# A change to a kernel

A Trainium2 kernel in raw Bass. Each change is traced through the code before it is run; then its result is given, and at the end why.

## The inputs

From the reference program:

~~~python
kernel_name = 'mk_gnn_resnorm_d4_gnn_r32_5c7e2c'
~~~

The reference program's inputs, by name, type and shape:

~~~text
x: float32 [3125, 96]
src: int32 [103125]
dst: int32 [103125]
edge_attr_96: float32 [103125, 96]
edge_weight: float32 [103125]
L0_gnn_weight: float32 [96, 96]
L0_gnn_bias: float32 [96]
L1_gnn_W1: float32 [96, 96]
L1_gnn_b1: float32 [96]
L1_gnn_W2: float32 [96, 96]
L1_gnn_b2: float32 [96]
L1_gnn_W3: float32 [96, 96]
L1_gnn_b3: float32 [96]
L2_gnn_W1: float32 [96, 96]
L2_gnn_b1: float32 [96]
L2_gnn_W2: float32 [96, 96]
L2_gnn_b2: float32 [96]
L2_gnn_gn1_w: float32 [96]
L2_gnn_gn1_b: float32 [96]
L2_gnn_gn1_a: float32 [96]
L2_gnn_gn2_w: float32 [96]
L2_gnn_gn2_b: float32 [96]
L2_gnn_gn2_a: float32 [96]
L3_gnn_Wq: float32 [96, 96]
L3_gnn_bq: float32 [96]
L3_gnn_Wk: float32 [96, 96]
L3_gnn_bk: float32 [96]
L3_gnn_We: float32 [96, 96]
L3_gnn_be: float32 [96]
L3_gnn_Wv: float32 [96, 96]
L3_gnn_bv: float32 [96]
~~~

## The kernel

This version passes the check below. Parts that the changes do not touch are left out, as marked.

~~~python
from contextlib import ExitStack
import numpy as np
import concourse.bass as bass
from concourse import mybir
F32 = mybir.dt.float32
BF16 = mybir.dt.bfloat16
I32 = mybir.dt.int32
ALU = mybir.AluOpType
ACT = mybir.ActivationFunctionType
AX = mybir.AxisListType
P = 128
HALF_P = P // 2
N = 3125
D = 96
# ... lines 15 to 17 left out
NT = -(-N // P)
NPAD = NT * P
LAST = N - (NT - 1) * P
COLS = 3136
BANK = 512
NB = -(-N // BANK)
BLOCKS = [(b * BANK, min(N, (b + 1) * BANK)) for b in range(NB)]
HALF = (NB // 2) * BANK
PB = 5
G = 8
NG = -(-E // (P * G))
ET = NG * G
EPAD = ET * P
DUMP = NPAD * COLS
# ... lines 32 to 36 left out
LANES = N // NT
# ... lines 38 to 43 left out
QPARTS = 3
Q_LANES = QPARTS * SPAN_Q
NQ = ET // Q4
SLOTS = 8
ROUNDS = NQ // SLOTS
ROWW = D + HEADS
# ... lines 50 to 56 left out
class Phase:
    def __init__(self, nc, stack, name):
        self.nc, self.stack, self.name, self.sems = nc, stack, name, []
# ... lines 60 to 63 left out
    def sb(self, name, shape, dt=F32):
        return self.stack.enter_context(self.nc.sbuf_tensor(f"{self.name}_{name}", shape, dt))
    def ps(self, name, shape):
        return self.stack.enter_context(self.nc.psum_tensor(f"{self.name}_{name}", shape, F32))
    def sem(self, name):
        self.sems.append(self.nc.alloc_semaphore(f"{self.name}_{name}"))
        return self.sems[-1]
# ... lines 71 to 90 left out
def build_adjacency(nc, key, dst_i, w_cols, src_flat, dst_flat, key_dram, dstf_dram, adj):
    ctx = ExitStack()
    with ctx:
        mem = Phase(nc, ctx, "build_adjacency")
        zero = mem.sb("zero", [P, COLS])
        w = mem.sb("w", [P, ET])
        rest = mem.sb("rest", [P, ET])
# ... lines 98 to 106 left out
        before = mem.sb("before", [P, P], BF16)
# ... lines 108 to 116 left out
        loaded = mem.sem("loaded")
# ... lines 118 to 121 left out
        consts_ready = mem.sem("consts_ready")
# ... lines 123 to 131 left out
        def _(sp):
# ... lines 133 to 138 left out
            def load(g, s):
                keys = key_dram[bass.ds(g * (G * P), G * P)].partition_broadcast(P)
                sp.dma_start(keyrow[:, s, :], keys).then_inc(row_landed[s], 16)
# ... lines 142 to 150 left out
        def _(act):
            act.wait_ge(zero_ready, 1)
            zeros = zero[:, :].unsqueeze(1).broadcast_to((P, 2, COLS))
            rows = adj[0:DUMP, :].rearrange("(t p c) two -> t p (c two)", p=P, c=COLS)
# ... lines 155 to 297 left out
def first_pass(nc, x_nm, adj, adj_count, adj_weight, x, agg):
    ctx = ExitStack()
    with ctx:
        mem = Phase(nc, ctx, "first_pass")
# ... lines 302 to 308 left out
        acc = mem.ps("acc", [P, NB * BANK])
        loaded = mem.sem("loaded")
# ... lines 311 to 319 left out
        rows = adj[0:DUMP, :].rearrange("(t p c) two -> t p c two", p=P, c=COLS)
# ... lines 321 to 323 left out
        def _(sp):
            sp.dma_start(x[:], x_nm).then_inc(loaded, 16)
            def load(t, s):
                sp.dma_start(pair[:, s], rows[bass.ds(t, 1)].squeeze(0)).then_inc(pair_landed[s], 16)
# ... lines 328 to 380 left out
        def _(dve):
# ... lines 382 to 405 left out
                for s in range(2):
                    scale(2 * i + s, s, i)
# ... lines 408 to 414 stand in the diff
        counts = mem.sb("counts", [P, NT, P], BF16)
        hot_lo = [mem.sb(f"hot_lo{s}", [P, 4, G, P], BF16) for s in range(2)]
# ... lines 417 to 438 left out
        rest_ready = mem.sem("rest_ready")
        piece_ready = mem.sem("piece_ready")
# ... lines 441 to 445 left out
        parts_ready = mem.sem("parts_ready")
        multiplied = mem.sem("multiplied")
# ... lines 448 to 453 stand in the diff
        tails_clear = mem.sem("tails_clear")
        overlap_clear = mem.sem("overlap_clear")
        folded = mem.sem("folded")
        odeg_ps = mem.sem("odeg_ps")
        odeg_ready = mem.sem("odeg_ready")
# ... lines 459 to 464 stand in the diff
            body(0, range(2, 4))
            for r in range(1, apart):
                body(r, range(4))
            if apart < LAST_ROUND:
                with eng.Fori(apart, LAST_ROUND) as r:
                    body(r, range(4))
# ... lines 471 to 476 stand in the diff
        def _(sp):
            sp.dma_start(x[0:LANES], x_lanes).then_inc(x_loaded, 16)
            for b in range(NT - 1):
                sp.wait_ge(block_done, b + 1)
# ... lines 481 to 495 stand in the diff
            nc.gpsimd.memset(nought[:], 0.0).then_inc(noughts_ready, 1)
            nc.gpsimd.memset(noughts[:], 0.0).then_inc(noughts_ready, 1)
            pool.wait_ge(hi_f_ready, 1)
            nc.gpsimd.memset(strip[:, :, :, slot(1)], 0.0).then_inc(strip_clear, 1)
            nc.gpsimd.memset(strip[:, :, :, slot(2).start:RING + REACH], 0.0).then_inc(strip_clear, 1)
            def clear(b, table, columns, done):
                nc.gpsimd.memset(strip[:, table, :, slot(b)][:, :, columns], 0.0).then_inc(done, 1)
            head, tail = slice(0, REACH), slice(REACH, LANES)
            for b in range(NT - 2):
                if b % SLOTS_B == 0:
                    pool.wait_ge(folded, b // SLOTS_B + 1)
                    nc.gpsimd.memset(strip[:, :, :, RING:RING + REACH], 0.0).then_inc(overlap_clear, 1)
                pool.wait_ge(converted, b + 1)
                clear(b, 0, head, heads_clear)
                pool.wait_ge(weights_stored[b % SLOTS_B], 16 * (b // SLOTS_B + 1))
# ... lines 511 to 516 stand in the diff
            nc.scalar.activation(lane_of[:], iota_i[:, 0:LANES + 1], ACT.Copy).then_inc(rows_ready, 1)
            act.wait_ge(rest_ready, 1)
            nc.scalar.activation(piece[:], parts[:, 2, :], ACT.Copy).then_inc(piece_ready, 1)
# ... lines 520 to 522 left out
            nc.scalar.activation(hi[:], hi_f[:], ACT.Copy).then_inc(hi_ready, 1)
            act.wait_ge(piece_ready, 1)
            nc.scalar.activation(parts[:, 1, :], piece[:], ACT.Copy).then_inc(middle_ready, 1)
            nc.scalar.activation(middle2[:], piece[:].unsqueeze(2).broadcast_to((P, ET, 2)), ACT.Copy).then_inc(middle_ready, 1)
            act.wait_ge(middle_ready, 1)
            def convert(r, n):
                if n == 0:
                    act.wait_ge(block_done, r - 1)
                    if reaches(r, 3):
                        act.wait_ge(counts_stored, 16 * (r - 2))
                some = slice(n * NT // 5, (n + 1) * NT // 5)
                done = nc.scalar.activation(counts[:, some, 0:LANES], strip[:, 0, some, bass.ds((r + 2) % SLOTS_B * LANES, LANES)], ACT.Copy)
                if n == 4:
                    done.then_inc(converted, 1)
            def body(r, batches):
                for k in batches:
                    g, s = 4 * r - 2 + k, k % 2
                    act.wait_ge(lo_ready, g + 1)
                    for j in range(G):
                        for part in range(2 if j < BY_ACT else 1):
                            done = nc.scalar.activation(hot_lo[s][:, 1 + part, j, :], hot_lo[s][:, 0, j, :], ACT.Copy,
                                                        scale=parts[:, part, bass.ds(g * G + j, 1)])
                        if j % 2 == 1:
                            done.then_inc(parts_ready, 1)
                            u = 4 * k + j // 2
                            if u in CONVERT_AT and reaches(r, 2):
                                convert(r, CONVERT_AT.index(u))
# ... lines 550 to 557 stand in the diff
            for k in range(54):
                nc.tensor.matmul(ps_four[k % 2][:, 0, 0:NT * REACH], nought[:], noughts[:], start=True, stop=True)
            def spots(g):
                why = "the first node of the place of a tile in the reach of its four, cut off at its end"
                _, at = nc.values_load_multi_w_load_instructions(in_reach[0:1, bass.ds(G * g, G)], engines=(mybir.EngineType.PE,), min_val=0,
# ... lines 563 to 592 left out
        def _(dve):
# ... lines 594 to 615 left out
            def places(g, s, half):
                n, m = PLACES // 2, G // 2
                table = place2[:, bass.ds(g * G + half * m, m), :].unsqueeze(2).broadcast_to((P, m, n, 2))
                row = place_of[:].rearrange("p (a two) -> p a two", two=2).unsqueeze(1).broadcast_to((P, m, n, 2))
# ... lines 620 to 631 left out
            def columns(g, n):
# ... lines 633 to 703 left out
            rounds(dve, body, LAST_ROUND)
            dve.wait_ge(odeg_ps, 1)
            nc.vector.tensor_scalar(ci[:], ps_odeg[:, 0:NT], 1.0, None, ALU.max).then_inc(odeg_ready, 1)
            dve.wait_ge(added, NQ)
            fold(LAST_ROUND + 1)
            dve.wait_ge(folded, (LAST_ROUND - 1) // SLOTS_B + 1)
# ... lines 710 to 716 stand in the diff
    W_SLOTS, C_SLOTS = 4, 4
    CHUNKS = NT // PB
    D3 = 3 * D
# ... lines 720 to 747 stand in the diff
        pos = mem.sb("pos", [P, NT])
        st = mem.sb("st", [P, 6])
# ... lines 750 to 754 left out
        mean5 = mem.sb("mean5", [P, PB])
        dif5 = mem.sb("dif5", [P, PB])
# ... lines 757 to 779 stand in the diff
        dis_max = mem.sem("dis_max")
        dis_sqrt = mem.sem("dis_sqrt")
# ... lines 782 to 800 left out
        hT_ready = mem.sem("hT_ready")
# ... lines 802 to 812 left out
        none_ready = mem.sem("none_ready")
        q_high = mem.sem("q_high")
        q_rest = mem.sem("q_rest")
        q_middle = mem.sem("q_middle")
# ... lines 817 to 825 stand in the diff
            return w_tab[c // 2][0:L].rearrange("p t c -> p (t c)")[:, at:at + PB * D3].rearrange("p (j d) -> p j d", d=D3)
        def count_job(j):
            return j // NT not in WEIGHTED
# ... lines 829 to 832 left out
        def chunk(c):
            return slice(PB * c, PB * (c + 1))
        def nodes(b):
# ... lines 836 to 842 stand in the diff
                    if n >= C_SLOTS:
                        before = n - C_SLOTS if n - C_SLOTS < NT else n - C_SLOTS + 3 * NT
                        sp.wait_ge(acc_done, before + 1)
                    sp.dma_start(c_tab[s][:].rearrange("p t c -> p (t c)"), c_blocks[j % NT]).then_inc(c_landed[s], 16)
                else:
                    n, s = w_index(j), w_index(j) % W_SLOTS
# ... lines 849 to 870 stand in the diff
            sp.dma_start(q3_dram[N:N + P, :], none_b[:]).then_inc(tables_stored, 16)
            for c in range(CHUNKS):
# ... lines 873 to 875 left out
                area = slice(PB * L * c, PB * L * (c + 1))
                sp.dma_start(kv_dram[area, :].rearrange("(t p) c -> p t c", p=L), kvq(c)[:, :, 0:2 * D]).then_inc(tables_stored, 16)
                if c < CHUNKS - 1:
# ... lines 879 to 888 stand in the diff
                pool.wait_ge(kvq_read[1], hi // 2)
                whole, left = kvq(c)[:, :, 2 * D:D3], rest[0][0:L]
                if c > 0:
                    pool.wait_ge(q3_ready, c)
                nc.gpsimd.tensor_copy(g3[0:L, chunk(c), 0:D], whole).then_inc(q_high, 1)
                pool.wait_ge(q_high, c + 1)
                nc.gpsimd.tensor_tensor(left, whole, g3[0:L, chunk(c), 0:D], ALU.subtract).then_inc(q_rest, 1)
                pool.wait_ge(q_rest, c + 1)
                nc.gpsimd.tensor_copy(g3[0:L, chunk(c), D:2 * D], left).then_inc(q_middle, 1)
                pool.wait_ge(q_middle, c + 1)
                nc.gpsimd.tensor_tensor(g3[0:L, chunk(c), 2 * D:D3], left, g3[0:L, chunk(c), D:2 * D], ALU.subtract).then_inc(q3_ready, 1)
        @block.scalar
        def _(act):
            def split(n, source):
                nc.scalar.copy(g3[0:L, chunk(n % CHUNKS), 0:D], source).then_inc(piece_ready, 1)
            def split_on(n):
                act.wait_ge(rest_ready, n + 1)
                nc.scalar.copy(g3[0:L, chunk(n % CHUNKS), D:2 * D], rest[n % 2][0:L]).then_inc(piece_ready, 1)
            for n in range(CHUNKS):
# ... lines 908 to 918 stand in the diff
            def first_g(b):
                act.wait_ge(x_ready, b + 1)
                if b == 0:
                    act.wait_ge(dis_ready, 1)
                nc.scalar.activation(g[0][0:L, b, :], x[0:L, b, :], ACT.Copy, scale=dis[0:L, b:b + 1]).then_inc(g_ready, 1)
            def out_copies(c):
                for t in range(PB * c, PB * (c + 1)):
                    if t % 2 == 0:
                        act.wait_ge(kvq_ps, t + 1)
                        nc.scalar.copy(kvq(c)[:, t - PB * c, :], ps_out[t % len(ps_out)][0:L, 0:D3]).then_inc(kvq_read[0], 1)
            def xT_copy(c):
                act.wait_ge(out_turned, c + 1)
                at = PB * c * L
                nc.scalar.copy(xT[0:D, at:at + 4 * L], acc[0][0:D, 0:4 * L])
                nc.scalar.copy(xT[0:D, at + 4 * L:at + PB * L], prod[0][0:D, 0:L]).then_inc(xT_ready, 1)
# ... lines 934 to 941 stand in the diff
                    else:
                        act.wait_ge(h_turned, c_index(j) + 1)
                        nc.scalar.copy(aggT[j % 2][0:D], turn[j % 2][0:D, 0:L]).then_inc(agg_ready, 1)
# ... lines 945 to 955 stand in the diff
                                first_g(late)
                    elif k == 3:
                        act.wait_ge(var_ready, NT + b + 1)
                        nc.scalar.activation(sd[:], mv[:, 1:2], ACT.Sqrt, bias=eps[:, 0:1]).then_inc(sd_ready, 1)
                        act.wait_ge(x_turned, b + 1)
                        nc.scalar.copy(feat[1][:, nodes(b)], turn[j % 2][0:D, 0:L]).then_inc(feat_ready, 1)
                    elif k > 3:
                        act.wait_ge(prod_done, j + 1)
                        nc.scalar.copy(feat[k % 2][:, nodes(b)], prod[j % 2][0:D, 0:L]).then_inc(prod_copied, 1)
                if k > 3:
# ... lines 966 to 969 left out
                    def relu(c):
                        area = slice(c * PB * L, (c + 1) * PB * L)
# ... lines 972 to 995 left out
        def _(pe):
            def turned(j):
                if count_job(j):
# ... lines 999 to 1001 left out
                    nc.tensor.transpose(turn[j % 2][0:D, 0:L], h[j % 2][0:L, :], ident[0:L, 0:L]).then_inc(h_turned, 1)
# ... lines 1003 to 1009 stand in the diff
                        pe.wait_ge(prod_copied, j - 2 - 4 * NT + 1)
# ... lines 1011 to 1016 stand in the diff
                    rows_in = D + (k == 0)
                    nc.tensor.matmul(out[0:L, 0:D], aggT[j % 2][0:rows_in], wsb[k][:], start=True, stop=True).then_inc(prod_done, 1)
            def x_turn(j):
                if j // NT == 3:
# ... lines 1021 to 1024 left out
                    nc.tensor.transpose(turn[j % 2][0:D, 0:L], x[0:L, b, :], ident[0:L, 0:L]).then_inc(x_turned, 1)
            def main(j, t):
                k, b = divmod(j, NT)
                if k in WEIGHTED:
# ... lines 1029 to 1033 left out
                    return nc.tensor.matmul(acc[j % 2][0:D, 0:L], g[(k - 1) % 2][0:L, t, :], w_tab[s][0:L, t, :], start=t == 0, stop=t == NT - 1)
                s = c_index(j) % C_SLOTS
                if t == 0:
                    pe.wait_ge(c_landed[s], 16 * (c_index(j) // C_SLOTS + 1))
                if b == 0:
                    if k == 0 and t % PB == 0:
                        pe.wait_ge(g3_ready, t // PB + 1)
                    if k == 4:
# ... lines 1042 to 1049 stand in the diff
                    if count_job(j - 2):
                        pe.wait_ge(sums_read, c_index(j - 2) + 1)
                    else:
                        pe.wait_ge(agg_ready, j - 2 + 1)
                for t in range(NT):
# ... lines 1055 to 1071 stand in the diff
                            turned(j - 1)
                        if t == at[1 if count_job(j - 1) else 0]:
# ... lines 1074 to 1118 left out
        def _(dve):
            def column(a, b):
                return a[0:L, b:b + 1]
            def spread(a, c):
                return a[0:L, chunk(c)].unsqueeze(2).broadcast_to((L, PB, D))
            def split(n, source):
                dve.wait_ge(piece_ready, 2 * n + 1)
                nc.vector.tensor_tensor(rest[n % 2][0:L], source, g3[0:L, chunk(n % CHUNKS), 0:D], ALU.subtract).then_inc(rest_ready, 1)
            def split_on(n):
                dve.wait_ge(piece_ready, 2 * n + 2)
# ... lines 1129 to 1167 stand in the diff
                if c_index(j) >= 2:
# ... lines 1169 to 1175 stand in the diff
                else:
                    nc.vector.reduce_sum(h[j % 2][0:L], pieces, axis=AX.X).then_inc(sums_read, 1)
                    dve.drain()
                    dve.sem_inc(h_ready, 1)
# ... lines 1180 to 1191 left out
            def finish(j):
# ... lines 1193 to 1209 left out
                nc.vector.tensor_copy(g3[0:L, b, 0:D], x[0:L, b, :])
                dve.drain()
                nc.vector.tensor_tensor(z[0:L], x[0:L, b, :], g3[0:L, b, 0:D], ALU.subtract)
                dve.drain()
# ... lines 1214 to 1219 stand in the diff
                nc.vector.memset(pos[:], 1.0)
                dve.drain()
                nc.vector.tensor_scalar(pos[0:L], dis[0:L], 0.0, None, ALU.is_gt)
                nc.vector.tensor_scalar(dis[0:L], dis[0:L], 1e-30, None, ALU.max)
                dve.drain()
                dve.sem_inc(dis_max, 1)
# ... lines 1226 to 1256 left out
            def residual(i, c):
                area = slice(c * PB * L, (c + 1) * PB * L)
# ... lines 1259 to 1287 left out
            def out_copies(c):
                for t in range(PB * c, PB * (c + 1)):
                    if t % 2 == 1:
                        dve.wait_ge(kvq_ps, t + 1)
                        nc.vector.tensor_copy(kvq(c)[:, t - PB * c, :], ps_out[t % len(ps_out)][0:L, 0:D3]).then_inc(kvq_read[1], 1)
# ... lines 1293 to 1296 left out
            sums(0)
            for j in range(1, NT):
# ... lines 1299 to 1305 stand in the diff
                finish(j)
                dve.drain()
# ... lines 1308 to 1343 left out
def first_layer_out(nc, ws, biases, ident, adj_weight, x, agg, w_deg, eps):
    ctx = ExitStack()
    with ctx:
        mem = Phase(nc, ctx, "first_layer_out")
# ... lines 1348 to 1354 left out
        no_in = mem.sb("no_in", [P, NT])
        cj = mem.sb("cj", [P, NT])
# ... lines 1357 to 1359 left out
        acc = mem.ps("acc", [P, NB * BANK])
        small = mem.ps("small", [P, NT, 2])
        loaded = mem.sem("loaded")
# ... lines 1363 to 1371 left out
        cj_max = mem.sem("cj_max")
        cj_sqrt = mem.sem("cj_sqrt")
# ... lines 1374 to 1378 left out
        def _(sp):
# ... lines 1380 to 1383 left out
            rest = adj_weight[N - LAST:N, N - LAST:N]
# ... lines 1385 to 1452 left out
def convolutions(nc, adj_count, adj_weight, weights, rows, columns, ident, x, w_deg, eps):
    W_PASSES, C_PASSES = 3, 2
# ... lines 1455 to 1457 left out
    with ctx:
        mem = Phase(nc, ctx, "convolutions")
# ... lines 1460 to 1465 left out
        wsb = [mem.sb(f"cw{k}", [D, D]) for k in range(W_PASSES + C_PASSES)]
# ... lines 1467 to 1470 left out
        pos = mem.sb("pos", [P, NT])
# ... lines 1472 to 1474 left out
        gst = mem.sb("gst", [D, NB, 6])
        gmv = mem.sb("gmv", [D, 2])
        gs = mem.sb("gs", [D, 8])
        acc = mem.ps("acc2", [P, NB * BANK])
        loaded = mem.sem("loaded")
# ... lines 1480 to 1494 left out
        hT_ready = mem.sem("hT_ready")
# ... lines 1496 to 1500 left out
        PASSES = W_PASSES + C_PASSES
        tables = [adj_weight] * W_PASSES + [adj_count] * C_PASSES
        @block.sync
        def _(sp):
# ... lines 1505 to 1510 left out
            def load(k, i, j):
                tile = tables[k].rearrange("(t p) c -> t p c", p=P)[bass.ds(SLOTS * i + j, 1)].squeeze(0)
                sp.dma_start(table[:, j, 0:N], tile[:, 0:N]).then_inc(table_landed[j], 16)
# ... lines 1514 to 1697 left out
        mem = Phase(nc, ctx, "examine_edges")
# ... lines 1699 to 1854 left out
def attention_tables(nc, kvq_w, kvq_b, kv_dram, q_dram, ident, x):
    ctx = ExitStack()
    with ctx:
        mem = Phase(nc, ctx, "attention_tables")
# ... lines 1859 to 1862 left out
        acc = mem.ps("acc3", [P, 4 * BANK])
        loaded = mem.sem("loaded")
# ... lines 1865 to 1869 left out
        tables_stored = mem.sem("tables_stored")
# ... lines 1871 to 1918 left out
def attention_windowed(nc, attr_T, we, src_i, rel, minus_node, first_node, dstf_dram, kv_dram, q3_dram, ident, x, eps, out):
    BANKS = 3
    ctx = ExitStack()
    with ctx:
        mem = Phase(nc, ctx, "attention_windowed")
# ... lines 1924 to 1950 left out
        loaded = mem.sem("loaded")
# ... lines 1952 to 1975 left out
        L = LANES
# ... lines 1977 to 1980 left out
        def _(sp):
# ... lines 1982 to 1984 left out
            def load(i, s):
                q = SLOTS * i + s
                if reaches(q, SLOTS):
                    sp.wait_ge(far_ready, q - SLOTS + 1)
                    sp.wait_ge(eq_ready, q - SLOTS + 1)
                sp.dma_start(attr[0:D, s, :], attr_T[:, bass.ds(q * (Q4 * P), Q4 * P)]).then_inc(edges_landed[s], 16)
                sp.dma_start(drow[:, s, :], dstf_dram[bass.ds(q * (Q4 * P), Q4 * P)].partition_broadcast(Q_LANES)).then_inc(edges_landed[s], 16)
                at = sp.value_load(first_node[0:1, bass.ds(q, 1)], min_val=0, max_val=N)
                sp.dma_start(q_rows[:, s, :], q3_rows[bass.ds(at * QPARTS, Q_LANES), :]).then_inc(edges_landed[s], 16)
# ... lines 1994 to 2225 left out
def attention_general(nc, attr_T, we, src_i, dst_i, dstf_dram, kv_dram, q_dram, sums_dram, total):
    ctx = ExitStack()
    with ctx:
        mem = Phase(nc, ctx, "attention_general")
# ... lines 2230 to 2233 left out
        before = mem.sb("abefore", [P, P])
# ... lines 2235 to 2254 left out
        loaded = mem.sem("loaded")
        consts_ready = mem.sem("consts_ready")
# ... lines 2257 to 2274 left out
        def _(sp):
            sp.dma_start(wes[:], we).then_inc(loaded, 16)
            sp.wait_ge(attr_ones, 1)
            def load(q, s, first=False):
                if not first:
                    sp.wait_ge(prep_ready, q - 1)
                    sp.wait_ge(e_ready, q - 1)
                sp.dma_start(attr[0:D, s, :], attr_T[:, bass.ds(q * (Q4 * P), Q4 * P)]).then_inc(edges_landed[s], 16)
                sp.dma_start(drow[:, s, :], dstf_dram[bass.ds(q * (Q4 * P), Q4 * P)].partition_broadcast(P)).then_inc(edges_landed[s], 16)
# ... lines 2284 to 2449 left out
        mem = Phase(nc, ctx, "attention_out")
# ... lines 2451 to 2484 left out
def build(nc, a):
    def dram(name, shape):
        return nc.dram_tensor(name, shape, F32).ap()
# ... lines 2488 to 2492 left out
    kv_dram = dram("kv_dram", [NPAD, 2 * D])
    q_dram = dram("q_dram", [Q_ROWS, D])
    sums_dram = [dram(f"sums_dram{i}", [ACC_ROWS, ROWW]) for i in range(NACC)]
    q3_dram = nc.dram_tensor("q3_dram", [N + P, QPARTS * D], BF16).ap()
    w_blocks = dram("w_blocks", [NT, P, NT * LANES])
    c_blocks = nc.dram_tensor("c_blocks", [NT, P, NT * P], BF16).ap()
    columns = [a[f"L2_gnn_{k}"] for k in ("b1", "gn1_w", "gn1_b", "gn1_a", "b2", "gn2_w", "gn2_b", "gn2_a")]
    with (
        nc.sbuf_tensor("ident", [P, P], F32) as ident,
        nc.sbuf_tensor("eps", [P, 2], F32) as eps,
        nc.sbuf_tensor("src_i", [P, ET], I32) as src_i,
        nc.sbuf_tensor("dst_i", [P, ET], I32) as dst_i,
        nc.sbuf_tensor("rel", [P, ET], F32) as rel,
        nc.sbuf_tensor("minus_node", [P, NQ], F32) as minus_node,
        nc.sbuf_tensor("first_node", [1, NQ], I32) as first_node,
        nc.sbuf_tensor("in_reach", [1, ET], I32) as in_reach,
        nc.sbuf_tensor("is_sorted", [1, 1], I32) as is_sorted,
        nc.sbuf_tensor("key", [P, ET], F32) as key,
# ... lines 2511 to 2516 stand in the diff
        parts = until_added.enter_context(nc.sbuf_tensor("parts", [P, 4, ET], F32))
        hi_f = until_added.enter_context(nc.sbuf_tensor("hi_f", [P, ET], F32))
        ring_col = until_added.enter_context(nc.sbuf_tensor("ring_col", [1, NQ], I32))
        examine_edges(nc, src_i, dst_i, a["dst_cols"], a["src_cols"], a["dst_flat"], a["w_cols"], dstf_dram, key, dst_f, rel, minus_node, first_node,
                      in_reach, is_sorted, parts, hi_f, ring_col, strip, ident, eps)
# ... lines 2522 to 2533 stand in the diff
            build_adjacency(nc, key, dst_i, a["w_cols"], a["src_flat"], a["dst_flat"], key_dram, dstf_dram, adj)
            with nc.sbuf_tensor("w_deg", [P, NT], F32) as w_deg:
                with nc.sbuf_tensor("agg", [P, NPAD], F32) as agg:
                    first_pass(nc, a["x_nm"], adj, adj_count, adj_weight, x, agg)
                    first_layer_out(nc, a["L0_gnn_weight"], a["L0_gnn_bias"], ident, adj_weight, x, agg, w_deg, eps)
# ... lines 2539 to 2542 left out
                with nc.sbuf_tensor("total_all", [P, NT, ROWW], F32) as total:
# ... lines 2544 to 2584 left out
~~~

## The check

Each version is built for the chip and then run in the instruction-level simulator with its race detector on. The run must end, and the outputs must be finite and agree with the reference within bounds. A version can fail by a data race, a semaphore race, a deadlock, NaN or inf, wrong values, a read of memory that it has not written, or a refusal by the build. The simulator fills memory that was never written with NaN and refuses most reads of bytes that still belong to an earlier tile.

## Change 1, to the kernel above

~~~diff
--- before.py
+++ after.py
@@ -408,7 +408,8 @@
             scale(NT - 1, 0, NT // 2)
             dve.wait_ge(tiles_done, NT)
             nc.vector.tensor_copy(agg[0:D + 2, HALF:N], acc[0:D + 2, HALF:N])
-def add_edges(nc, key, dst_f, ring_col, in_reach, parts, hi_f, strip, x_lanes, ident, ci, x, w_blocks, c_blocks, last_stored):
+def add_edges(nc, key, dst_f, ring_col, in_reach, parts, hi_f, strip, x_lanes, ident, ci, x, w_blocks, c_blocks, last_stored,
+              first_table, first_landed):
     ctx = ExitStack()
     with ctx:
         mem = Phase(nc, ctx, "add_edges")
@@ -448,6 +449,7 @@
         added = mem.sem("added")
         block_done = mem.sem("block_done")
         converted = mem.sem("converted")
+        last_converted = mem.sem("last_converted")
         weights_stored = [mem.sem(f"weights_stored{q}") for q in range(SLOTS_B)]
         counts_stored = mem.sem("counts_stored")
         heads_clear = mem.sem("heads_clear")
@@ -459,6 +461,7 @@
         osd_ready = mem.sem("osd_ready")
         block = ctx.enter_context(nc.Block())
         LAST_ROUND = NT
+        last_counts = hot_lo[1][:].rearrange("p v g c -> p (v g c)")[:, 0:NT * P].rearrange("p (t c) -> p t c", c=P)
         BY_ACT = G // 2
         CONVERT_AT = (5, 7, 8, 10, 11)
         def rounds(eng, body, apart):
@@ -471,6 +474,9 @@
             body(LAST_ROUND, range(NG - (4 * LAST_ROUND - 2)))
         def slot(q):
             return slice((q % SLOTS_B) * LANES, (q % SLOTS_B + 1) * LANES)
+        def last_part(n):
+            some = slice(n * NT // 5, (n + 1) * NT // 5)
+            return last_counts[:, some, 0:LANES], strip[:, 0, some, slot(NT - 1)]
         def is_last(g):
             return isinstance(g, int) and g == NG - 1
         @block.sync
@@ -481,15 +487,15 @@
                 sp.dma_start(w_blocks[b].rearrange("p (t c) -> p t c", c=LANES), strip[:, 1, :, slot(b)]).then_inc(weights_stored[b % SLOTS_B], 16)
                 sp.wait_ge(converted, b + 1)
                 sp.dma_start(c_blocks[b], counts[:].rearrange("p t c -> p (t c)")).then_inc(counts_stored, 16)
+                if b == NT - 3:
+                    sp.wait_ge(counts_stored, 16)
+                    sp.dma_start(first_table[:].rearrange("p t c -> p (t c)"), c_blocks[0]).then_inc(first_landed, 16)
             for q in range(SLOTS_B):
                 sp.wait_ge(weights_stored[q], 16 * -(-(NT - 1 - q) // SLOTS_B))
             sp.wait_ge(counts_stored, 16 * (NT - 1))
             sp.wait_ge(x_loaded, 16)
-            b = NT - 1
-            sp.wait_ge(block_done, b + 1)
-            sp.dma_start(w_blocks[b].rearrange("p (t c) -> p t c", c=LANES), strip[:, 1, :, slot(b)]).then_inc(last_stored, 16)
-            sp.wait_ge(converted, b + 1)
-            sp.dma_start(c_blocks[b], counts[:].rearrange("p t c -> p (t c)")).then_inc(last_stored, 16)
+            sp.wait_ge(last_converted, 5)
+            sp.dma_start(c_blocks[NT - 1], last_counts.rearrange("p t c -> p (t c)")).then_inc(last_stored, 16)
         @block.gpsimd
         def _(pool):
             nc.gpsimd.iota(iota_i[:], pattern=[[1, PLACES]], base=0, channel_multiplier=0).then_inc(iota_ready, 1)
@@ -511,6 +517,8 @@
                 clear(b, 1, head, heads_clear)
                 clear(b, 0, tail, tails_clear)
                 clear(b, 1, tail, tails_clear)
+            pool.wait_ge(block_done, NT)
+            nc.gpsimd.tensor_copy(*last_part(4)).then_inc(last_converted, 1)
         @block.scalar
         def _(act):
             act.wait_ge(iota_ready, 1)
@@ -550,8 +558,9 @@
             rounds(act, body, 3)
             act.wait_ge(odeg_ready, 1)
             nc.scalar.activation(ci[:], ci[:], ACT.Sqrt).then_inc(osd_ready, 1)
-            for n in range(5):
-                convert(LAST_ROUND + 1, n)
+            act.wait_ge(block_done, NT)
+            for n in (0, 1):
+                nc.scalar.copy(*last_part(n)).then_inc(last_converted, 1)
         @block.tensor
         def _(pe):
             pe.wait_ge(noughts_ready, 2)
@@ -710,7 +719,11 @@
             finish(LAST_ROUND + 1)
             dve.wait_ge(osd_ready, 1)
             nc.vector.reciprocal(ci[:], ci[:])
-def graph_layers(nc, w_blocks, c_blocks, weights, rows, columns, kvq_w, kvq_b, kv_dram, q3_dram, ident, ci, x, eps, last_stored):
+            dve.wait_ge(block_done, NT)
+            for n in (2, 3):
+                nc.vector.tensor_copy(*last_part(n)).then_inc(last_converted, 1)
+def graph_layers(nc, w_blocks, c_blocks, weights, rows, columns, kvq_w, kvq_b, kv_dram, q3_dram, ident, ci, x, eps, last_stored,
+                 strip, first_table, first_landed):
     PASSES = 6
     JOBS = PASSES * NT
     WEIGHTED = (1, 2, 3)
@@ -720,28 +733,21 @@
     ctx = ExitStack()
     with ctx:
         mem = Phase(nc, ctx, "graph_layers")
-        w_tab = [mem.sb(f"w_tab{s}", [P, NT, LANES]) for s in range(W_SLOTS)]
-        feat = [mem.sb(f"feat{s}", [D, N]) for s in range(2)]
-        g = [mem.sb(f"g{s}", [P, NT, D]) for s in range(2)]
-        wrow = mem.sb("wrow", [NT, NT, LANES])
-        gst = mem.sb("gst", [D, NT, 6])
+        c_tab = [first_table] + [mem.sb(f"c_tab{s}", [P, NT, P], BF16) for s in range(1, C_SLOTS)]
+        g3 = mem.sb("g3", [P, NT, D3 + 2], BF16)
+        y5 = [mem.sb(f"y5_{s}", [P, PB, D]) for s in range(2)]
+        rest = [mem.sb(f"rest{s}", [P, PB, D]) for s in range(2)]
         h = [mem.sb(f"h{s}", [P, D]) for s in range(2)]
         y = [mem.sb(f"y{s}", [P, D]) for s in range(2)]
         z = mem.sb("z", [P, D])
         aggT = [mem.sb(f"aggT{s}", [D + 1, LANES]) for s in range(2)]
         no_msg = [mem.sb(f"no_msg{s}", [P, D]) for s in range(2)]
-        c_tab = [mem.sb(f"c_tab{s}", [P, NT, P], BF16) for s in range(C_SLOTS)]
-        g3 = mem.sb("g3", [P, NT, D3], BF16)
-        crow = mem.sb("crow", [NT, NT, LANES], BF16)
-        rest = [mem.sb(f"rest{s}", [P, PB, D]) for s in range(2)]
         wkvq = mem.sb("wkvq", [D + 1, D3])
         none = mem.sb("none", [P, 2 * D])
         none_b = mem.sb("none_b", [P, QPARTS * D], BF16)
         wsb = [mem.sb(f"w{k}", [D + (k == 0), D]) for k in range(PASSES)]
         bias_row = [None] + [mem.sb(f"b{k}", [P, D]) for k in range(1, 4)]
         cols = mem.sb("cols", [D, 8])
-        one_b = mem.sb("one_b", [NT, 1], BF16)
-        one_f = mem.sb("one_f", [NT, 1])
         no_in = mem.sb("no_in", [P, NT])
         cj = mem.sb("cj", [P, NT])
         dis = mem.sb("dis", [P, NT])
@@ -757,23 +763,30 @@
         var5 = mem.sb("var5", [P, PB])
         sd5 = mem.sb("sd5", [P, PB])
         shift5 = mem.sb("shift5", [P, PB])
-        y5 = [mem.sb(f"y5_{s}", [P, PB, D]) for s in range(2)]
+        w_tab = [mem.sb(f"w_tab{s}", [P, NT, LANES]) for s in range(W_SLOTS)]
+        g = [mem.sb(f"g{s}", [P, NT, D]) for s in range(2)]
+        wrow = mem.sb("wrow", [NT, NT, LANES])
+        wsum = mem.sb("wsum", [NT, LANES])
+        feat = [mem.sb(f"feat{s}", [D, N]) for s in range(2)]
+        gst = mem.sb("gst", [D, NT, 6])
         acc = [mem.ps(f"acc{s}", [P, BANK]) for s in range(2)]
         turn = [mem.ps(f"turn{s}", [P, BANK]) for s in range(2)]
         prod = [mem.ps(f"prod{s}", [P, BANK]) for s in range(2)]
         deg = [mem.ps(f"deg{s}", [P, BANK]) for s in range(2)]
         ps_out = [deg[0], deg[1], acc[1], prod[1]]
         loaded = mem.sem("loaded")
-        crow_loaded = mem.sem("crow_loaded")
+        first_loaded = mem.sem("first_loaded")
         wrow_loaded = mem.sem("wrow_loaded")
         consts_ready = mem.sem("consts_ready")
         w_landed = [mem.sem(f"w_landed{s}") for s in range(W_SLOTS)]
-        c_landed = [mem.sem(f"c_landed{s}") for s in range(C_SLOTS)]
+        c_landed = [first_landed] + [mem.sem(f"c_landed{s}") for s in range(1, C_SLOTS)]
         rest_ready = mem.sem("rest_ready")
         piece_ready = mem.sem("piece_ready")
         g3_ready = mem.sem("g3_ready")
         g_ready = mem.sem("g_ready")
-        in_ps = mem.sem("in_ps")
+        column_ready = mem.sem("column_ready")
+        no_in_ready = mem.sem("no_in_ready")
+        wsum_ready = mem.sem("wsum_ready")
         w_deg_ps = mem.sem("w_deg_ps")
         cj_max = mem.sem("cj_max")
         cj_sqrt = mem.sem("cj_sqrt")
@@ -817,9 +830,10 @@
         q3_ready = mem.sem("q3_ready")
         last_q3_ready = mem.sem("last_q3_ready")
         tables_stored = mem.sem("tables_stored")
-        mem.sems.append(last_stored)
+        mem.sems.extend((last_stored, first_landed))
         block = ctx.enter_context(nc.Block())
         L = LANES
+        W_DEG_AT = 17
         xT = w_tab[3][:].rearrange("p t c -> p (t c)")
         def kvq(c):
             at = (c % 2) * PB * D3
@@ -836,7 +850,6 @@
             return slice(L * b, L * (b + 1))
         @block.sync
         def _(sp):
-            c_rows = c_blocks[:, L + 1, :].rearrange("b (t c) -> t b c", c=P)[:, :, 0:L]
             def load(j):
                 if count_job(j):
                     n, s = c_index(j), c_index(j) % C_SLOTS
@@ -849,22 +862,28 @@
                     if n >= W_SLOTS:
                         sp.wait_ge(acc_done, j - W_SLOTS + 1)
                     sp.dma_start(w_tab[s][:].rearrange("p t c -> p (t c)"), w_blocks[j % NT]).then_inc(w_landed[s], 16)
-            load(0)
-            sp.dma_start(crow[:, 0:NT - 1, :], c_rows[:, 0:NT - 1, :]).then_inc(crow_loaded, 16)
             load(1)
-            for k in range(PASSES):
+            sp.dma_start(wsb[0][0:D], weights[0]).then_inc(first_loaded, 16)
+            sp.dma_start(wsb[0][D:D + 1], rows[0].unsqueeze(0)).then_inc(first_loaded, 16)
+            load(2)
+            load(3)
+            for k in range(1, PASSES):
                 sp.dma_start(wsb[k][0:D], weights[k]).then_inc(loaded, 16)
-            sp.dma_start(wsb[0][D:D + 1], rows[0].unsqueeze(0)).then_inc(loaded, 16)
             for k in range(1, 4):
                 sp.dma_start(bias_row[k][:], rows[k].partition_broadcast(P)).then_inc(loaded, 16)
             for k in range(8):
                 sp.dma_start(cols[:, k:k + 1], columns[k].unsqueeze(1)).then_inc(loaded, 16)
             sp.dma_start(wkvq[0:D, :], kvq_w).then_inc(loaded, 16)
             sp.dma_start(wkvq[D:D + 1, :], kvq_b).then_inc(loaded, 16)
-            sp.wait_ge(last_stored, 32)
-            sp.dma_start(crow[:, NT - 1, :], c_rows[:, NT - 1, :]).then_inc(crow_loaded, 16)
-            sp.dma_start(wrow[:], w_blocks[:, L + 1, :].rearrange("b (t c) -> t b c", c=L)).then_inc(wrow_loaded, 16)
-            for j in range(2, JOBS):
+            last_weights = strip[:, 1, :, 0:L]
+            for j in range(4, 4 + 5):
+                load(j)
+                some = chunk(j - 4)
+                sp.dma_start(w_blocks[NT - 1].rearrange("p (t c) -> p t c", c=L)[:, some, :], last_weights[:, some, :]).then_inc(last_stored, 16)
+            load(9)
+            sp.wait_ge(last_stored, 16 * 6)
+            sp.dma_start(wrow[:], w_blocks[:, L + 1, :].rearrange("b (t c) -> b t c", c=L)).then_inc(wrow_loaded, 16)
+            for j in range(10, JOBS):
                 load(j)
             sp.wait_ge(none_ready, 2)
             sp.dma_start(kv_dram[N:NPAD, :], none[0:NPAD - N, :]).then_inc(tables_stored, 16)
@@ -879,10 +898,21 @@
                     sp.wait_ge(q3_ready, c + 1)
                 else:
                     sp.wait_ge(last_q3_ready, 1)
-                sp.dma_start(q3_dram[area, :].rearrange("(t p) c -> p t c", p=L), g3[0:L, chunk(c), :]).then_inc(tables_stored, 16)
+                sp.dma_start(q3_dram[area, :].rearrange("(t p) c -> p t c", p=L), g3[0:L, chunk(c), 0:D3]).then_inc(tables_stored, 16)
             sp.wait_ge(tables_stored, 16 * (2 + 2 * CHUNKS))
         @block.gpsimd
         def _(pool):
+            nc.gpsimd.memset(g3[:, :, D3:D3 + 2], 1.0).then_inc(column_ready, 1)
+            def scaled(c):
+                if c >= 2:
+                    pool.wait_ge(piece_ready, 2 * (c - 2) + 1)
+                    pool.wait_ge(rest_ready, c - 1)
+                nc.gpsimd.tensor_tensor(y5[c % 2][0:L], x[0:L, chunk(c), :], ci[0:L, chunk(c)].unsqueeze(2).broadcast_to((L, PB, D)),
+                                        ALU.mult).then_inc(hT_ready, 1)
+            for c in range(CHUNKS):
+                scaled(c)
+            nc.gpsimd.memset(none[:], 0.0).then_inc(none_ready, 1)
+            nc.gpsimd.memset(none_b[:], 0.0).then_inc(none_ready, 1)
             for c in range(CHUNKS - 1):
                 hi = PB * (c + 1)
                 pool.wait_ge(kvq_read[0], (hi + 1) // 2)
@@ -908,11 +938,11 @@
                 act.wait_ge(hT_ready, n + 1)
                 split(n, y5[n % 2][0:L])
                 split_on(n)
-            act.wait_ge(cj_max, 1)
-            nc.scalar.activation(cj[:], cj[:], ACT.Sqrt).then_inc(cj_sqrt, 1)
             def own_rows(b):
+                act.wait_ge(cj_max, b + 1)
+                nc.scalar.activation(cj[0:L, b:b + 1], cj[0:L, b:b + 1], ACT.Sqrt).then_inc(cj_sqrt, 1)
+                act.wait_ge(no_in_ready, b + 1)
                 nc.scalar.activation(no_msg[b % 2][0:L], x[0:L, b, :], ACT.Copy, scale=no_in[0:L, b:b + 1]).then_inc(no_msg_ready, 1)
-            own_rows(0)
             def deviation(b):
                 act.wait_ge(var_ready, b + 1)
                 nc.scalar.activation(sd[:], mv[:, 1:2], ACT.Sqrt, bias=eps[:, 0:1]).then_inc(sd_ready, 1)
@@ -934,8 +964,8 @@
             for k in range(PASSES):
                 for b in range(NT):
                     j = k * NT + b
-                    if j < NT - 1:
-                        own_rows(j + 1)
+                    if k == 0:
+                        own_rows(b)
                     if k in WEIGHTED:
                         act.wait_ge(acc_done, j + 1)
                         nc.scalar.copy(aggT[j % 2][0:D], acc[j % 2][0:D, 0:L]).then_inc(agg_ready, 1)
@@ -945,11 +975,12 @@
                     if k == 0:
                         if b > 0:
                             deviation(b - 1)
-                        if b == 2:
+                        if b == W_DEG_AT:
                             act.wait_ge(dis_max, 1)
                             nc.scalar.activation(dis[:], dis[:], ACT.Sqrt).then_inc(dis_sqrt, 1)
-                        if b > 2:
-                            first_g(b - 3)
+                        if b > W_DEG_AT:
+                            for late in range(4 * (b - W_DEG_AT - 1), min(4 * (b - W_DEG_AT), b - 2)):
+                                first_g(late)
                         if b == NT - 1:
                             deviation(b)
                             for late in range(b - 2, NT):
@@ -1003,7 +1034,9 @@
             def product(j):
                 k, b = divmod(j, NT)
                 if j == 0:
-                    pe.wait_ge(loaded, 16 * (PASSES + 4 + 8 + 2))
+                    pe.wait_ge(first_loaded, 32)
+                if j == NT:
+                    pe.wait_ge(loaded, 16 * (PASSES - 1 + 3 + 8 + 2))
                 pe.wait_ge(agg_ready, j + 1)
                 if j >= 2:
                     if (j - 2) // NT > 3:
@@ -1011,6 +1044,8 @@
                     else:
                         pe.wait_ge(prod_read, j - 2 + 1)
                 out = prod[j % 2]
+                if j == 0:
+                    pe.wait_ge(consts_ready, 1)
                 if k > 3:
                     nc.tensor.matmul(out[0:D, 0:L], wsb[k][:], aggT[j % 2][0:D], start=True, stop=True).then_inc(prod_done, 1)
                 else:
@@ -1042,8 +1077,9 @@
                         pe.wait_ge(g3_ready, CHUNKS + t + 1)
                     if k == 5 and t % PB == 0:
                         pe.wait_ge(g3_ready, CHUNKS + NT + t // PB + 1)
-                return nc.tensor.matmul(acc[j % 2][:, 0:D3], c_tab[s][0:L, t, :], g3[0:L, t, :], start=t == 0, stop=t == NT - 1)
-            pe.wait_ge(consts_ready, 1)
+                width = D3 + (k == 0)
+                return nc.tensor.matmul(acc[j % 2][:, 0:width], c_tab[s][0:L, t, :], g3[0:L, t, 0:width], start=t == 0, stop=t == NT - 1)
+            pe.wait_ge(column_ready, 1)
             for j in range(JOBS):
                 k, b = divmod(j, NT)
                 if j >= 2:
@@ -1055,17 +1091,10 @@
                     last = main(j, t)
                     if t == NT - 1:
                         last.then_inc(acc_done, 1)
-                    if j == 0 and t == NT - 1:
-                        pe.wait_ge(crow_loaded, 32)
-                        for i in range(NT):
-                            row = nc.tensor.matmul(deg[0][0:L, i:i + 1], crow[:, i, :], one_b[:], start=True, stop=True)
-                        row.then_inc(in_ps, 1)
-                    if j == 2 and t == 3:
-                        pe.wait_ge(wrow_loaded, 16)
-                        for i in range(NT):
-                            row = nc.tensor.matmul(deg[1][0:L, i:i + 1], wrow[:, i, :], one_f[:], start=True, stop=True)
-                        row.then_inc(w_deg_ps, 1)
-                    at = (8, 16) if count_job(j) else (6, 10)
+                    if j == W_DEG_AT and t == 23:
+                        pe.wait_ge(wsum_ready, 5)
+                        nc.tensor.transpose(deg[1][0:L, 0:NT], wsum[:], ident[0:NT, 0:NT]).then_inc(w_deg_ps, 1)
+                    at = (6, 10) if not count_job(j) else (11, 19) if k == 0 else (8, 16)
                     fresh = b == 0 and k in (4, 5)
                     if j >= 1 and not (b == 0 and k == 5):
                         if t == at[0] and count_job(j - 1):
@@ -1129,39 +1158,16 @@
                 nc.vector.tensor_tensor(g3[0:L, chunk(n % CHUNKS), 2 * D:D3], rest[n % 2][0:L], g3[0:L, chunk(n % CHUNKS), D:2 * D],
                                         ALU.subtract).then_inc(g3_ready, 1)
                 dve.drain()
-            nc.vector.memset(none[:], 0.0).then_inc(none_ready, 1)
-            nc.vector.memset(none_b[:], 0.0).then_inc(none_ready, 1)
-            for s in range(2):
-                nc.vector.memset(aggT[s][D:D + 1, :], 1.0)
-            nc.vector.memset(one_b[:], 1.0)
-            nc.vector.memset(one_f[:], 1.0)
-            dve.drain()
-            dve.sem_inc(consts_ready, 1)
-            def scaled(c):
-                nc.vector.tensor_tensor(y5[c % 2][0:L], x[0:L, chunk(c), :], spread(ci, c), ALU.mult).then_inc(hT_ready, 1)
-            scaled(0)
             for c in range(CHUNKS):
-                dve.drain()
-                if c + 1 < CHUNKS:
-                    scaled(c + 1)
+                dve.wait_ge(hT_ready, c + 1)
                 split(c, y5[c % 2][0:L])
                 if c > 0:
                     split_on(c - 1)
+            for s in range(2):
+                nc.vector.memset(aggT[s][D:D + 1, :], 1.0)
+            dve.drain()
+            dve.sem_inc(consts_ready, 1)
             split_on(CHUNKS - 1)
-            dve.wait_ge(in_ps, 1)
-            dve.wait_ge(last_stored, 32)
-            nc.vector.tensor_scalar(pos[0:L], deg[0][0:L, 0:NT], 0.0, None, ALU.is_gt)
-            nc.vector.tensor_scalar(no_in[0:L], deg[0][0:L, 0:NT], 0.0, None, ALU.is_le)
-            nc.vector.memset(cj[:], 1.0)
-            dve.drain()
-            nc.vector.tensor_scalar(cj[0:L], deg[0][0:L, 0:NT], 1.0, None, ALU.max)
-            dve.drain()
-            dve.sem_inc(cj_max, 1)
-            dve.wait_ge(cj_sqrt, 1)
-            nc.vector.reciprocal(cj[0:L], cj[0:L])
-            dve.drain()
-            nc.vector.tensor_tensor(cj[0:L], cj[0:L], pos[0:L], ALU.mult)
-            dve.drain()
             def sums(j):
                 b = j % NT
                 dve.wait_ge(acc_done, j + 1)
@@ -1169,7 +1175,12 @@
                     dve.wait_ge(h_turned, c_index(j) - 1)
                 pieces = acc[j % 2][0:L, 0:D3].rearrange("p (k c) -> p c k", k=3)
                 if j < NT:
+                    in_degree = acc[j % 2][0:L, D3:D3 + 1]
+                    nc.vector.tensor_scalar(column(cj, b), in_degree, 1.0, None, ALU.max).then_inc(cj_max, 1)
+                    nc.vector.tensor_scalar(column(no_in, b), in_degree, 0.0, None, ALU.is_le).then_inc(no_in_ready, 1)
                     nc.vector.reduce_sum(z[0:L], pieces, axis=AX.X).then_inc(sums_read, 1)
+                    dve.wait_ge(cj_sqrt, b + 1)
+                    nc.vector.reciprocal(column(cj, b), column(cj, b))
                     dve.drain()
                     dve.wait_ge(no_msg_ready, b + 1)
                     nc.vector.scalar_tensor_tensor(h[j % 2][0:L], z[0:L], column(cj, b), no_msg[j % 2][0:L], ALU.mult, ALU.add).then_inc(h_ready, 1)
@@ -1214,6 +1225,10 @@
                 nc.vector.tensor_copy(g3[0:L, b, D:2 * D], z[0:L])
                 dve.drain()
                 nc.vector.tensor_tensor(g3[0:L, b, 2 * D:D3], z[0:L], g3[0:L, b, D:2 * D], ALU.subtract).then_inc(g3_ready, 1)
+            def weight_sums(n):
+                dve.wait_ge(wrow_loaded, 16)
+                some = slice(n * L // 5, (n + 1) * L // 5)
+                nc.vector.reduce_sum(wsum[:, some], wrow[:, :, some].rearrange("b t c -> b c t"), axis=AX.X).then_inc(wsum_ready, 1)
             def degrees():
                 dve.wait_ge(w_deg_ps, 1)
                 nc.vector.tensor_scalar(dis[0:L], deg[1][0:L, 0:NT], 1.0, None, ALU.add)
@@ -1299,7 +1314,9 @@
                 sums(j)
                 finish(j - 1)
                 dve.drain()
-                if j == 2:
+                if W_DEG_AT - 6 <= j < W_DEG_AT - 1:
+                    weight_sums(j - W_DEG_AT + 6)
+                if j == W_DEG_AT:
                     degrees()
             finish(NT - 1)
             for j in range(NT, 4 * NT):
@@ -2511,6 +2528,7 @@
         nc.sbuf_tensor("dst_f", [P, ET], F32) as dst_f,
         nc.sbuf_tensor("ci", [P, NT], F32) as ci,
         nc.sbuf_tensor("x", [P, NT, D], F32) as x,
+        nc.sbuf_tensor("first_table", [P, NT, P], BF16) as first_table,
         ExitStack() as until_added,
     ):
         strip = until_added.enter_context(nc.sbuf_tensor("strip", [P, 2, NT, RING + REACH], F32))
@@ -2522,12 +2540,15 @@
         in_order = nc.values_load(is_sorted[0:1, 0:1], min_val=0, max_val=1)
         with nc.If(in_order == 1):
             last_stored = nc.alloc_semaphore("last_stored")
-            add_edges(nc, key, dst_f, ring_col, in_reach, parts, hi_f, strip, a["x_lanes"], ident, ci, x, w_blocks, c_blocks, last_stored)
+            first_landed = nc.alloc_semaphore("first_landed")
+            add_edges(nc, key, dst_f, ring_col, in_reach, parts, hi_f, strip, a["x_lanes"], ident, ci, x, w_blocks, c_blocks, last_stored,
+                      first_table, first_landed)
             until_added.close()
             graph_layers(nc, w_blocks, c_blocks,
                          [a[k] for k in ("L0_gnn_weight", "L1_gnn_W1", "L1_gnn_W2", "L1_gnn_W3", "L2_gnn_W1", "L2_gnn_W2")],
                          [a[k] for k in ("L0_gnn_bias", "L1_gnn_b1", "L1_gnn_b2", "L1_gnn_b3")], columns, a["kvq_w"], a["kvq_b"],
-                         kv_dram, q3_dram, ident, ci, x, eps, last_stored)
+                         kv_dram, q3_dram, ident, ci, x, eps, last_stored,
+                         strip, first_table, first_landed)
             attention_windowed(nc, a["attr_T"], a["we"], src_i, rel, minus_node, first_node, dstf_dram, kv_dram, q3_dram,
                                ident, x, eps, a["out"])
         with nc.Else():
~~~

### Trace

1. Hunks in order.
- add_edges gains `first_table, first_landed`, the semaphore `last_converted`, and `last_counts` (a view of hot_lo[1]). `last_part(n)` gives a destination and a source in strip table 0.
- SP loads first_table at b == NT-3. The final w_blocks store leaves add_edges, and the final c_blocks store comes from `last_counts`.
- Pool, ACT and DVE convert parts 4, 0-1 and 2-3.
- graph_layers: allocation reordered, crow/one_b/one_f gone, g3 two columns wider, wsum new, semaphores changed.
- SP: load(0) gone, `first_loaded` new, the last weights stored from `strip` in five pieces, wrow transposed.
- Pool takes `scaled` and the memsets of none and none_b.
- ACT: own_rows per block, square root of dis at W_DEG_AT = 17, first_g in batches of four.
- PE: first product waits, a ones column in pass 0, transpose of wsum at job 17.
- DVE: setup, per-block cj and no_in, weight_sums, degrees at 17.
- build: first_table allocated, arguments passed.

2. Is first_table loaded from a finished c_blocks[0]? SP at b = 22 does `sp.wait_ge(counts_stored, 16)`. Stores share that semaphore, but convert waits `act.wait_ge(counts_stored, 16 * (r - 2))` before it overwrites counts. Block 22 is converted only after 352, so stores 0 to 21 have landed. The DMA page of the Trainium skill says only the full count shows landing, and that count is held here. In graph_layers c_landed[0] is first_landed, so job 0 waits 16 and job 4's load takes it to 32, which matches `16 * (c_index(j) // C_SLOTS + 1)`.

3. Do the converted parts fit and stay ordered? NT*P = 3200 bf16 elements fit hot_lo[1]'s 4*8*128 = 4096. Parts 0-1, 2-3 and 4 cover tiles 0-24, giving 2+2+1 = 5 for `sp.wait_ge(last_converted, 5)`. Each engine waits `block_done` at NT first. DVE reaches fold(LAST_ROUND + 1) only after `dve.wait_ge(added, NQ)`, so the PE readers of hot_lo[1] should be done. Columns 125-127 keep old contents, but they reach only output rows 125-127, and DVE reads `acc[j % 2][0:L, ...]`. The Pool copy is SBUF to SBUF, hence legal.

4. The strip is read after `until_added.close()`. Can a new buffer overwrite slot 0 of table 1 first? convert uses (r+2) % SLOTS_B for block r-2, so SLOTS_B is 4, slot(24) is slot 0, and `strip[:, 1, :, 0:L]` is the right block. Table 1 starts 100*(500+REACH) bytes into strip. `0:NT * REACH` in a 512-column bank bounds REACH by 20, hence at most 52000.
   Ahead of w_tab stand c_tab 19200, g3 14500, y5 and rest 7680, h, y and z 1920, aggT 1000, no_msg 768, wkvq 1152, none and none_b 1344, wsb 2304, bias rows 1152, then small ones: roughly 51.6 to 52 KB. REACH, padding and lines 750-754 are left out, so the edge stays open. The rest of the slot lies under w_tab and the start of g. load(25) follows `sp.wait_ge(last_stored, 16 * 6)`, and first_g follows dis, so those are ordered.

5. Counts on last_stored: one c_blocks store plus five pieces is 6*16 = 96, as waited. `loaded`: 5 weights, 3 biases, 8 columns and 2 kvq is 18, as `PASSES - 1 + 3 + 8 + 2`. first_loaded is 32. Every sum agrees.

6. Pool's `scaled(c)` reuses y5 for c >= 2 after piece_ready 2(c-2)+1 and rest_ready c-1. ACT's split(c-2) is increment 2(c-2)+1 and DVE's split(c-2) is increment c-1, so both readers are finished. The operands lie in SBUF and start at partition 0.

7. In-degree: g3's columns 288-289 are set by Pool, and PE waits column_ready. Width 289 fits a bank. For b = 0, DVE increments cj_max and no_in_ready, ACT takes the square root, and DVE waits cj_sqrt before the reciprocal. ACT's own_rows(b) comes first in its loop body, so each side is fed in turn, at b = 24 likewise.

8. Weight degrees: weight_sums runs at j = 11 to 15 with n = 0 to 4, giving wsum_ready 5. PE waits for it at job 17, t = 23, after DVE needed nothing past job 16, t = 11. wrow now holds b on partitions, the sum over t gives [b, c], and the transpose gives [c, b] in deg[1]. At b = 17 ACT runs deviation(16) before waiting dis_max, and DVE runs finish(16) before degrees. No cycle arises there.

9. Do the batches of first_g cover all 25 blocks? The range is `range(4 * (b - W_DEG_AT - 1), min(4 * (b - W_DEG_AT), b - 2))`.
   - b = 18: range(0, 4). b = 19: 4-7. b = 20: 8-11. b = 21: range(12, min(16, 19)) = 12-15.
   - b = 22: range(16, min(20, 20)) = 16-19.
   - b = 23: range(20, min(24, 21)) = 20 only.
   - b = 24: range(24, min(28, 22)) is empty.
   - The tail at b == NT-1, `for late in range(b - 2, NT)`, gives 22, 23, 24.

   Block 21 is in none of them. The old code gave first_g(b-3) = 21 at b = 24, with the same tail. Thus first_g(21) never runs.

10. Consequence: each first_g ends in `.then_inc(g_ready, 1)`, so pass 0 ends with g_ready at 24, not 25. Pass 1 multiplies `g[(k - 1) % 2][0:L, t, :]` for all t from 0 to 24. The exact wait is in lines 1029-1033, left out. Any wait for the whole of g[0], by tile or at once, needs 25 before job 25 can end. Further increments of g_ready would come from results of pass 1, which need job 25's acc_done. PE stops, then ACT at acc_done 26, DVE behind it, and SP at its next table slots.

11. With a per-tile wait, t = 21 could pass on the 22nd increment (block 22) and read g[0] tile 21 before the stop at t = 24. Those bytes, some 110 KB past strip's start, would lie over parts, which was written earlier, so NaN is unlikely there. A refusal of that stale read is the rival outcome; the stop on g_ready is the one that a wait by count forces in either form.

12. Weighing: the missing block 21 is certain on every schedule. The layout edge of step 4 is only possible. The forecast is a hang at the first job of pass 1, with PE one short on g_ready. Second is a refused read of g[0] tile 21.

Verdict before the run: it deadlocks (chance of passing: 4 in 100).

### Result

The version read memory that it had not written, or went out of bounds.

~~~text
RuntimeError: Attempt to read data for sbuf tensor graph_layers_g0 (id: 113) accessed memory that's potentially conflicting with
  - parts (line 2535, 
~~~

## Trying a fix

Steps 9 and 11 found it: `first_g(21)` never runs, so the reported `graph_layers_g0` (id 113) is likely read at tile 21 over old `parts` (line 2535; message cut there). The tail must start at 21, where the batches end, keeping `g_ready` in block order.

~~~diff
--- before.py
+++ after.py
@@ -984,5 +984,5 @@
                         if b == NT - 1:
                             deviation(b)
-                            for late in range(b - 2, NT):
+                            for late in range(b - 3, NT):
                                 first_g(late)
                     elif k == 3:
~~~

The batches end at block 20, and the tail at b = 24 now runs 21, 22, 23 and 24, so every tile of g[0] is written once and g_ready reaches 25 in block order. `deviation(24)` already precedes the tail, so x_ready for block 21 adds no new wait cycle. No count or space changes. What remains is a fault in later passes that the stop hid, or the layout edge of step 4; both look less likely than a pass. Chance of passing: 88 in 100.

The patched version passed the check.

The pass confirms that the missing block was the only fault that the check meets here; the patched version was not run on a chip. The patch cures the fault: with the tail at `b - 3`, blocks 0 to 24 each have one writer. It gives up no part of the change; block 21 is scaled after `deviation(24)` like its three neighbours. That the read was of tile 21 rests on left-out lines, as "likely" says.

## Why change 1 failed

The rule comes from the code: every tile that the matmul reads must have a writer. Before the change, `first_g(b - 3)` at b = 24 covered block 21, just ahead of the tail. A chip would be harmed too (not run): PE would stop, as only 24 increments come from pass 0, and under a wait per tile the matmul would take stale bytes before that.

The trace in hindsight. Step 9 found the missing block correctly. Step 12 went wrong in ranking "a hang at the first job of pass 1" first, and step 11 in setting aside the refused read because "the stop on g_ready is the one that a wait by count forces in either form". Both forms would stop, but under a wait per tile t = 21 comes before t = 24, so the read of the unwritten tile is met first. That was step 11's own first sentence.

The form of the wait is left out. The printed neighbour `pe.wait_ge(g3_ready, CHUNKS + t + 1)` for pass 4, and the block-by-block increments of `g_ready`, made the per-tile form the likelier one.

The layout edge left open in step 4 also stands in the patched version, which passed, since the patch touches only the range of the tail.

To carry over. When a loop that produced one tile per trip is batched with a clipped end, list every index through the last trips and the tail. If one is missing, compare the first read of that tile with the first wait that runs short, as a later tile's increment can satisfy the earlier wait.
